# A change to a kernel

A Trainium2 kernel in raw Bass for eight cores. Each change is traced through the code before it is run; then its result is given, and at the end why.

## The inputs

From the reference program:

~~~python
kernel_name = 'mk_rec_standalone_d1_rec_r8_054f4d'
~~~

The reference program's inputs, by name, type and shape, before any split over the cores:

~~~text
r_sequence_ids: int32 [1024, 200]
r_retrieved_indices: int32 [1024, 50]
L0_rec_item_embeddings: float32 [12500, 512]
L0_rec_W_rec: float32 [512, 512]
L0_rec_b_rec: float32 [512]
L0_rec_gate_W: float32 [512, 1024]
L0_rec_gate_b: float32 [512]
L0_rec_proj_W: float32 [12500, 512]
L0_rec_proj_b: float32 [12500]
~~~

## The kernel

This version passes the check below.

~~~python
from contextlib import ExitStack
import concourse.bass as bass
from concourse import mybir
ACT = mybir.ActivationFunctionType
ALU = mybir.AluOpType
F32 = mybir.dt.float32
F32R = mybir.dt.float32r
BF16 = mybir.dt.bfloat16
I32 = mybir.dt.int32
U16 = mybir.dt.uint16
U8 = mybir.dt.uint8
FP8 = mybir.dt.float8e5
P = 128
CORES = 8
BATCH, SEQ, TOPK, ITEMS, HID = 1024, 200, 50, 12500, 512
ROWS = BATCH // CORES
KT = HID // P
HI = -(-(ITEMS + 1) // P)
TILE_HIST, TILE_RETR = SEQ // 2, TOPK // 2
TILE_IDS = TILE_HIST + TILE_RETR
LO_WORDS, HI_WORDS = P // 2, HI // 2
RETR_WEIGHT = 256
FP8_ONE, FP8_RETR_WEIGHT = 0x3C, 0x5C
NO_ITEM = 63 << 8
SIDE, DUP = 4, 4
GROUP_ROWS = 4 * [24] + [16, 8, 4, 4]
GROUP_FIRST = [sum(GROUP_ROWS[:g]) for g in range(len(GROUP_ROWS))]
GROUPS, G = len(GROUP_ROWS), max(GROUP_ROWS)
ONEHOTS = 4
ACT_GROUPS = 4
TABLE_ROWS = 8
TABLE_SPANS = [(g, r, min(r + TABLE_ROWS, GROUP_FIRST[g] + GROUP_ROWS[g]))
               for g in range(GROUPS) for r in range(GROUP_FIRST[g], GROUP_FIRST[g] + GROUP_ROWS[g], TABLE_ROWS)]
TABLES = len(TABLE_SPANS)
TABLE_SLOTS = 3
WARM_UP, BETWEEN, KEEP_BUSY = 31, {0: 4, 1: 4, 2: 4}, 5
NCOL = 512
NBLK = -(-ITEMS // NCOL)
LAST_COLS = ITEMS - (NBLK - 1) * NCOL
BIAS_P, BIAS_N = 125, 100
QUARTERS = 4
QUARTER = P // QUARTERS
BIAS_COLS = NBLK // QUARTERS * NCOL + LAST_COLS
E_UNITS = HI // 2
W_UNITS = NBLK * KT // 2
UNITS = E_UNITS + W_UNITS
RAW, EXTRA, PARTS = 16, 8, 4
TAIL = 2
COUNT_AT = 2
BIAS_STORE, BIAS_LOAD = 20, 36
GATE_AFTER = RAW - 1
EARLY_SPLITS, SPLIT_AT = 1, 1
STAGE = 3
STORES = [sum(i % STAGE == s for i in list(range(NBLK // 2)) + [NBLK // 2 - 1, NBLK // 2]) for s in range(STAGE)]
assert NBLK % QUARTERS == 1 and ROWS == P and TILE_IDS <= P and HI % 2 == 0 and BIAS_P * BIAS_N == ITEMS and TAIL < PARTS
assert SEQ < RETR_WEIGHT and TOPK < RETR_WEIGHT
assert 4 * EXTRA * 2 * HID <= 2 * G * ONEHOTS * 2 * (LO_WORDS + HI_WORDS)
EARLY = (2 * 2 * G * ONEHOTS * (LO_WORDS + HI_WORDS) + 2 * (LO_WORDS + SIDE * HI_WORDS + P + DUP * 2 * ROWS)
         + (2 * 4 + 5 * 2) * 2 * ROWS + 2 * HI * ROWS)
SPARE = EARLY - 4 * (EXTRA * 2 * HID + STAGE * 2 * NCOL + 2 * HID + 5 * KT * ROWS) - 2 * BIAS_COLS
def group_tables(g):
    return [i for i in range(TABLES) if TABLE_SPANS[i][0] == g]
def block_cols(n):
    return NCOL if n < NBLK - 1 else LAST_COLS
def raw_slot(u):
    if u < E_UNITS:
        return u % RAW
    w = (u - E_UNITS) % (RAW + EXTRA)
    return RAW + w if w < EXTRA else (E_UNITS + w - EXTRA) % RAW
def raw_before(u):
    return next((v for v in range(u - 1, -1, -1) if raw_slot(v) == raw_slot(u)), None)
def raw_loads(u):
    return sum(raw_slot(v) == raw_slot(u) for v in range(u + 1))
def load_order():
    order, w = [], E_UNITS
    for u in range(E_UNITS):
        order.append(u)
        if u == GATE_AFTER:
            order.append("gate")
        if u >= RAW + 4 and u % 4 == 0 and w < E_UNITS + EXTRA:
            order.append(w)
            w += 1
    return order + list(range(w, UNITS))
def build(nc, ids, emb, w_rec, b_rec, w_gate, b_gate, w_proj, b_proj, out):
    bias_dram = nc.dram_tensor("bias_dram", (3, ITEMS), BF16, kind="Internal").ap()
    with ExitStack() as ctx:
        def sb(name, shape, dt, stack=ctx):
            return stack.enter_context(nc.sbuf_tensor(name, shape, dt))
        def sem(name):
            return ctx.enter_context(nc.semaphore(name))
        raw = sb("raw", [P, RAW, 2 * HID], F32)
        high = sb("high", [P, PARTS, 2 * HID], F32R)
        low = sb("low", [P, PARTS, 2 * HID], F32R)
        weight = sb("weight", [P, PARTS, 2, 2, ROWS], F32R)
        ident = sb("ident", [P, P], F32)
        ones = sb("ones", [P, P], BF16)
        brec_sb = sb("brec_sb", [P, KT], F32)
        bgate_sb = sb("bgate_sb", [P, KT], F32)
        bias_sb = sb("bias_sb", [P, BIAS_N], F32)
        bias_part = sb("bias_part", [P, 3, BIAS_N], BF16)
        row_i = sb("row_i", [P, 1], I32)
        is_hist = sb("is_hist", [P, 1], F32)
        is_retr = sb("is_retr", [P, 1], F32)
        wrap = sb("wrap", [P, 1], F32)
        bad_hist = sb("bad_hist", [P, 1], F32)
        word_factor = sb("word_factor", [P, 1], F32)
        word_shift = sb("word_shift", [P, 1], F32)
        length = sb("length", [P, 1], F32)
        recip = sb("recip", [P, 1], F32)
        sigmoid_out = sb("sigmoid_out", [P, 1], F32)
        with ExitStack() as early:
            lo_word = sb("lo_word", [P, ONEHOTS, 2 * G, LO_WORDS], U16, early)
            hi_word = sb("hi_word", [P, ONEHOTS, 2 * G // SIDE, HI_WORDS, SIDE], U16, early)
            lo_ramp = sb("lo_ramp", [P, LO_WORDS], U16, early)
            hi_ramp = sb("hi_ramp", [P, HI_WORDS, SIDE], U16, early)
            column = sb("column", [P, P], U16, early)
            lo_runs = sb("lo_runs", [P, 2 * ROWS, DUP], U16, early)
            raw_ids = sb("raw_ids", [P, 2 * ROWS], I32, early)
            from_end = sb("from_end", [P, 2 * ROWS], F32, early)
            no_item = sb("no_item", [P, 2 * ROWS], BF16, early)
            mask = sb("mask", [P, 2, ROWS], BF16, early)
            item = sb("item", [P, 2 * ROWS], U16, early)
            lo_id = sb("lo_id", [P, 2 * ROWS], U16, early)
            hi_id = sb("hi_id", [P, 2 * ROWS], U16, early)
            counts = sb("counts", [P, HI, ROWS], U16, early)
        with ExitStack() as later:
            raw_extra = sb("raw_extra", [P, EXTRA, 2 * HID], F32, later)
            bias_row = sb("bias_row", [P, BIAS_COLS], BF16, later)
            stage = sb("stage", [P, STAGE, 2 * NCOL], F32, later)
            pooled = sb("pooled", [P, HID], F32, later)
            retr = sb("retr", [P, HID], F32, later)
            pooled_t = sb("pooled_t", [P, KT, ROWS], F32, later)
            retr_t = sb("retr_t", [P, KT, ROWS], F32, later)
            user = sb("user", [P, KT, ROWS], F32, later)
            gate = sb("gate", [P, KT, ROWS], F32, later)
            mix = sb("mix", [P, KT, ROWS], F32, later)
            sb("spare", [P, SPARE // 4], F32, later)
            wgate_sb = sb("wgate_sb", [P, 2 * KT, HID], F32, later)
            wrec_sb = sb("wrec_sb", [P, KT, HID], F32, later)
        mix_high, mix_low = (weight[:, slot, :, :, :].rearrange("p t w b -> p (t w) b") for slot in (0, 1))
        psum = ctx.enter_context(nc.psum_tensor("psum", [P, 8, 512], F32))
        hist_sum, retr_sum = psum[:, 0, :], psum[:, 1, :]
        table = psum[:, 2:8, :].rearrange("p (s c) (d n) -> p s (c d) n", s=TABLE_SLOTS, d=TABLE_ROWS // 2)
        valid_count = psum[:, 2, 0:1]
        pooled_turn = psum[:, 2:4, 0:2 * P].rearrange("p h (k b) -> p h k b", k=2)
        retr_turn = psum[:, 4, :].rearrange("p (k b) -> p k b", k=KT)
        user_sum = [psum[:, bank, 0:ROWS] for bank in (5, 6, 7, 0)]
        gate_sum = [psum[:, bank, 0:ROWS] for bank in (1, 2, 3, 4)]
        logits = [psum[:, bank, 0:NCOL] for bank in (5, 6, 7, 0, 1, 2, 3, 4)]
        def raw_of(u):
            s = raw_slot(u)
            return raw[:, s, :] if s < RAW else raw_extra[:, s - RAW, :]
        def width(u):
            return 2 * HID if u < E_UNITS else 2 * block_cols((u - E_UNITS) // 2)
        def cols_of(g):
            return slice(2 * GROUP_FIRST[g], 2 * (GROUP_FIRST[g] + GROUP_ROWS[g]))
        def sets_of(g):
            return 2 * GROUP_ROWS[g] // SIDE
        lo_bytes = lo_word.rearrange("p s c w -> p (s c w)").bitcast(FP8)\
            .rearrange("p (s c v) -> p s c v", s=ONEHOTS, v=P)
        hi_bytes = hi_word.rearrange("p s h j r -> p (s h j r)").bitcast(FP8)\
            .rearrange("p (s h j r c) -> p s h j r c", s=ONEHOTS, h=2 * G // SIDE, r=SIDE, c=2)
        count_bytes = counts.bitcast(U8).rearrange("p h (b c) -> p h c b", c=2)
        ids_loaded = sem("ids_loaded")
        small_loaded = sem("small_loaded")
        raw_loaded = [sem(f"raw_loaded{s}") for s in range(RAW + EXTRA)]
        weights_loaded = sem("weights_loaded")
        bias_stored = sem("bias_stored")
        bias_loaded = sem("bias_loaded")
        stored = [sem(f"stored{s}") for s in range(STAGE)]
        ramps_ready = sem("ramps_ready")
        dve_step = sem("dve_step")
        mask_ready = sem("mask_ready")
        lo_split = sem("lo_split")
        lo_spread = sem("lo_spread")
        hi_compared = sem("hi_compared")
        lo_compared = sem("lo_compared")
        late_hi_ready = sem("late_hi_ready")
        hi_ready = sem("hi_ready")
        lo_ready = sem("lo_ready")
        table_ready = sem("table_ready")
        table_taken = sem("table_taken")
        count_ready = sem("count_ready")
        length_ready = sem("length_ready")
        bias_ready = sem("bias_ready")
        high_ready = sem("high_ready")
        low_ready = sem("low_ready")
        hist_weight_ready = sem("hist_weight_ready")
        retr_weight_ready = sem("retr_weight_ready")
        early_weight_ready = sem("early_weight_ready")
        unit_used = sem("unit_used")
        hist_done = sem("hist_done")
        pooled_ready = sem("pooled_ready")
        pooled_turned = sem("pooled_turned")
        pooled_t_ready = sem("pooled_t_ready")
        retr_ready = sem("retr_ready")
        retr_turned = sem("retr_turned")
        retr_t_ready = sem("retr_t_ready")
        user_done = sem("user_done")
        user_ready = sem("user_ready")
        gate_done = sem("gate_done")
        gate_ready = sem("gate_ready")
        mix_ready = sem("mix_ready")
        block_taken = sem("block_taken")
        block = ctx.enter_context(nc.Block())
        @block.sync
        def _(sp):
            def load_unit(u):
                before = raw_before(u)
                if before is not None:
                    sp.wait_ge(low_ready, before + 1)
                elif raw_slot(u) >= RAW:
                    sp.wait_ge(unit_used, 1)
                src = emb[u] if u < E_UNITS else w_proj[u - E_UNITS]
                sp.dma_start(raw_of(u)[:, 0:width(u)], src[:, 0:width(u)]).then_inc(raw_loaded[raw_slot(u)], 16)
            sp.dma_start(raw_ids[:, :], ids).then_inc(ids_loaded, 16)
            for step in load_order():
                if step == "gate":
                    sp.dma_start(wgate_sb[:, :, :], w_gate).then_inc(weights_loaded, 16)
                    sp.dma_start(wrec_sb[:, :, :], w_rec).then_inc(weights_loaded, 16)
                else:
                    load_unit(step)
                    if step == RAW - 1:
                        sp.dma_start(brec_sb[:, :], b_rec).then_inc(small_loaded, 16)
                        sp.dma_start(bgate_sb[:, :], b_gate).then_inc(small_loaded, 16)
                        sp.dma_start(bias_sb[0:BIAS_P, :], b_proj).then_inc(small_loaded, 16)
        @block.gpsimd
        def _(pool):
            nc.gpsimd.iota(row_i[:, :], pattern=[[0, 1]], base=0, channel_multiplier=1).then_inc(ramps_ready, 1)
            nc.gpsimd.memset(ones[:, :], 1.0).then_inc(ramps_ready, 1)
            nc.gpsimd.iota(hi_ramp[:, :, :], pattern=[[2 * P, HI_WORDS], [0, SIDE]], base=P,
                           channel_multiplier=0).then_inc(ramps_ready, 1)
            nc.gpsimd.iota(lo_ramp[:, :], pattern=[[2, LO_WORDS]], base=1, channel_multiplier=0)\
                .then_inc(ramps_ready, 1)
            nc.gpsimd.iota(column[:, :], pattern=[[1, P]], base=0, channel_multiplier=0).then_inc(ramps_ready, 1)
        @block.scalar
        def _(act):
            def spread_lo(cols):
                nc.scalar.activation(lo_runs[:, cols, :],
                                     lo_id[:, cols].unsqueeze(2).broadcast_to([P, cols.stop - cols.start, DUP]),
                                     ACT.Copy).then_inc(lo_spread, 1)
            def take_table(i):
                _, first, stop = TABLE_SPANS[i]
                act.wait_ge(table_ready, i + 1)
                nc.scalar.activation(
                    counts[:, :, first:stop],
                    table[:, i % TABLE_SLOTS, 0:stop - first, 0:HI].rearrange("p b h -> p h b"),
                    ACT.Copy).then_inc(table_taken, 1)
            def hi_onehots(g):
                act.wait_ge(hi_compared, g + 1)
                words = hi_word[:, g % ONEHOTS, 0:sets_of(g)]
                nc.scalar.activation(words, words, ACT.Relu, scale=word_factor[:, :], bias=word_shift[:, :])\
                    .then_inc(hi_ready, 1)
            def retr_weight(u):
                nc.scalar.activation(weight[:, u % PARTS, :, 1, :], count_bytes[:, 2 * u:2 * u + 2, 1, :],
                                     ACT.Copy).then_inc(retr_weight_ready, 1)
            def split_high(u):
                act.wait_ge(raw_loaded[raw_slot(u)], 16 * raw_loads(u))
                if u >= PARTS:
                    act.wait_ge(unit_used, u - PARTS + 1)
                nc.scalar.activation(high[:, u % PARTS, 0:width(u)], raw_of(u)[:, 0:width(u)],
                                     ACT.Copy).then_inc(high_ready, 1)
            def store_bias():
                act.wait_ge(bias_ready, 1)
                act.dma_start(bias_dram.rearrange("j (p n) -> p j n", p=BIAS_P),
                              bias_part[0:BIAS_P, :, :]).then_inc(bias_stored, 16)
            def load_bias():
                act.wait_ge(bias_stored, 16)
                whole = bias_dram[:, 0:(NBLK - 1) * NCOL].rearrange("j (n c) -> j n c", c=NCOL)
                for r in range(QUARTERS):
                    act.dma_start(bias_row[QUARTER * r:QUARTER * r + 3, 0:NBLK // QUARTERS * NCOL],
                                  whole[:, r::QUARTERS, :]).then_inc(bias_loaded, 16)
                act.dma_start(bias_row[0:3, NBLK // QUARTERS * NCOL:], bias_dram[:, (NBLK - 1) * NCOL:])\
                    .then_inc(bias_loaded, 16)
            def take_logits(n):
                s, half = n // 2 % STAGE, n % 2
                act.wait_ge(unit_used, E_UNITS + (n + 1) * KT // 2)
                if n // 2 >= STAGE and half == 0:
                    act.wait_ge(stored[s], 16 * (n // 2 // STAGE))
                nc.scalar.activation(stage[:, s, half * NCOL:half * NCOL + block_cols(n)], logits[n % 8][:, 0:block_cols(n)],
                                     ACT.Copy).then_inc(block_taken, 1)
            def store(first, blocks):
                s = first // 2 % STAGE
                act.wait_ge(block_taken, first + blocks)
                half, cols = first % 2, sum(block_cols(n) for n in range(first, first + blocks))
                act.dma_start(out[:, first * NCOL:first * NCOL + cols],
                              stage[:, s, half * NCOL:half * NCOL + cols]).then_inc(stored[s], 16)
            act.wait_ge(ramps_ready, 2)
            nc.scalar.activation(sigmoid_out[:, :], ones[:, 0:1], ACT.Sigmoid)
            act.wait_ge(lo_split, 1)
            spread_lo(cols_of(0))
            spread_lo(slice(cols_of(0).stop, 2 * ROWS))
            for g in range(GROUPS):
                if g < ACT_GROUPS:
                    hi_onehots(g)
                if g > 0:
                    for i in group_tables(g - 1):
                        take_table(i)
                if g == SPLIT_AT:
                    for u in range(EARLY_SPLITS):
                        split_high(u)
            for i in group_tables(GROUPS - 1):
                take_table(i)
            act.wait_ge(table_taken, TABLES)
            for u in range(E_UNITS):
                if u >= EARLY_SPLITS:
                    split_high(u)
                    retr_weight(u)
                if u == BIAS_STORE:
                    store_bias()
                if u == BIAS_LOAD:
                    load_bias()
            split_high(E_UNITS)
            split_high(E_UNITS + 1)
            for half in range(2):
                act.wait_ge(pooled_turned, half + 1)
                nc.scalar.activation(pooled_t[:, 2 * half:2 * half + 2, :], pooled_turn[:, half, :, :],
                                     ACT.Copy).then_inc(pooled_t_ready, 1)
            act.wait_ge(unit_used, E_UNITS)
            nc.scalar.activation(retr[:, :], retr_sum, ACT.Copy, scale=1.0 / TOPK).then_inc(retr_ready, 1)
            act.wait_ge(small_loaded, 48)
            for o in range(KT):
                act.wait_ge(user_done, o + 1)
                nc.scalar.activation(user[:, o, :], user_sum[o], ACT.Identity,
                                     bias=brec_sb[:, o:o + 1]).then_inc(user_ready, 1)
                if o == 1:
                    act.wait_ge(retr_turned, 1)
                    nc.scalar.activation(retr_t[:, :, :], retr_turn, ACT.Copy).then_inc(retr_t_ready, 1)
            split_high(E_UNITS + 2)
            split_high(E_UNITS + 3)
            for o in range(KT):
                act.wait_ge(gate_done, o + 1)
                nc.scalar.activation(gate[:, o, :], gate_sum[o], ACT.Sigmoid,
                                     bias=bgate_sb[:, o:o + 1]).then_inc(gate_ready, 1)
            for n in range(NBLK):
                for w in (2 * n + PARTS, 2 * n + PARTS + 1):
                    if w < W_UNITS:
                        split_high(E_UNITS + w)
                    if w == 2 * n + PARTS and n >= 2 and n % 2 == 0 and n < NBLK - 1:
                        store(n - 2, 2)
                take_logits(n)
                if n >= NBLK - 3:
                    store(n, 1)
            for s in range(STAGE):
                act.wait_ge(stored[s], 16 * STORES[s])
        @block.vector
        def _(dve):
            steps = [0]
            def then(ins):
                steps[0] += 1
                ins.then_inc(dve_step, 1)
                dve.wait_ge(dve_step, steps[0])
            def find_items():
                dve.wait_ge(ids_loaded, 16)
                nc.vector.tensor_scalar(from_end[:, :], raw_ids[:, :], 0.0, wrap[:, :], ALU.is_lt, ALU.mult)\
                    .then_inc(dve_step, 1)
                nc.vector.tensor_scalar(no_item[:, :], raw_ids[:, :], 0.0, bad_hist[:, :], ALU.is_equal, ALU.mult)
                steps[0] += 1
                dve.wait_ge(dve_step, steps[0])
                then(nc.vector.scalar_tensor_tensor(raw_ids[:, :], raw_ids[:, :], is_retr[:, :], from_end[:, :],
                                                    ALU.add, ALU.add))
                then(nc.vector.scalar_tensor_tensor(item[:, :], raw_ids[:, :], float(ITEMS), no_item[:, :],
                                                    ALU.min, ALU.max))
            def split_items():
                nc.vector.tensor_scalar(lo_id[:, :], item[:, :], P - 1, None, ALU.bitwise_and).then_inc(lo_split, 1)
                then(nc.vector.tensor_scalar(hi_id[:, :], item[:, :], -P & 0x3FFF, None, ALU.bitwise_and))
            def count_ids():
                nc.vector.tensor_scalar(mask[:, :, :].rearrange("p t (s r) -> p s t r", r=SIDE),
                                        raw_ids[:, :].rearrange("p (s t r) -> p s t r", t=2, r=SIDE),
                                        0.0, None, ALU.not_equal).then_inc(mask_ready, 1)
            def compare_hi(g):
                if g >= ONEHOTS:
                    dve.wait_ge(table_ready, group_tables(g - ONEHOTS)[-1] + 1)
                shape = [P, sets_of(g), HI_WORDS, SIDE]
                ids = hi_id[:, cols_of(g)].rearrange("p (s r) -> p s r", r=SIDE)
                nc.vector.tensor_tensor(hi_word[:, g % ONEHOTS, 0:sets_of(g)],
                                        hi_ramp[:, :, :].unsqueeze(1).broadcast_to(shape),
                                        ids.unsqueeze(2).broadcast_to(shape), ALU.bitwise_xor)\
                    .then_inc(hi_compared, 1)
            def compare_lo(g):
                dve.wait_ge(lo_spread, 1 if g == 0 else 2)
                cols = cols_of(g)
                shape = [P, cols.stop - cols.start, LO_WORDS // DUP, DUP]
                nc.vector.tensor_tensor(
                    lo_word[:, g % ONEHOTS, 0:cols.stop - cols.start, :].rearrange("p c (a b) -> p c a b", b=DUP),
                    lo_ramp[:, :].rearrange("p (a b) -> p a b", b=DUP).unsqueeze(1).broadcast_to(shape),
                    lo_runs[:, cols, :].unsqueeze(2).broadcast_to(shape), ALU.bitwise_xor).then_inc(lo_compared, 1)
            def hi_onehots(g):
                dve.wait_ge(hi_compared, g + 1)
                words = hi_word[:, g % ONEHOTS, 0:sets_of(g)]
                nc.vector.tensor_scalar(words, words, word_factor[:, :], word_shift[:, :], ALU.mult, ALU.add)\
                    .then_inc(late_hi_ready, 1)
            def lo_onehots(g):
                dve.wait_ge(lo_compared, g + 1)
                words = lo_word[:, g % ONEHOTS, 0:2 * GROUP_ROWS[g], :]
                nc.vector.tensor_scalar(words, words, float(-255 * FP8_ONE), float(FP8_ONE << 8), ALU.mult, ALU.add)\
                    .then_inc(lo_ready, 1)
            def hist_weight(u):
                if u >= PARTS:
                    dve.wait_ge(high_ready, u + 1)
                nc.vector.tensor_copy(weight[:, u % PARTS, :, 0, :], count_bytes[:, 2 * u:2 * u + 2, 0, :])\
                    .then_inc(hist_weight_ready, 1)
            def split_low(u):
                dve.wait_ge(high_ready, u + 1)
                nc.vector.tensor_tensor(low[:, u % PARTS, 0:width(u)], raw_of(u)[:, 0:width(u)],
                                        high[:, u % PARTS, 0:width(u)].bitcast(F32), ALU.subtract)\
                    .then_inc(low_ready, 1)
            def split_bias():
                dve.wait_ge(small_loaded, 48)
                whole, parts = bias_sb[0:BIAS_P, :], bias_part[0:BIAS_P, :, :]
                then(nc.vector.tensor_copy(parts[:, 0, :], whole))
                then(nc.vector.tensor_tensor(whole, whole, parts[:, 0, :], ALU.subtract))
                then(nc.vector.tensor_copy(parts[:, 1, :], whole))
                then(nc.vector.tensor_tensor(whole, whole, parts[:, 1, :], ALU.subtract))
                nc.vector.tensor_copy(parts[:, 2, :], whole).then_inc(bias_ready, 1)
            dve.wait_ge(ramps_ready, 1)
            then(nc.vector.tensor_scalar(is_hist[:, :], row_i[:, :], float(TILE_HIST), None, ALU.is_lt))
            then(nc.vector.tensor_scalar(wrap[:, :], is_hist[:, :], float(-ITEMS), float(ITEMS), ALU.mult, ALU.add))
            nc.vector.tensor_scalar(is_retr[:, :], is_hist[:, :], -1.0, 1.0, ALU.mult, ALU.add)
            nc.vector.tensor_scalar(bad_hist[:, :], is_hist[:, :], float(NO_ITEM), None, ALU.mult)
            then(nc.vector.tensor_scalar(word_shift[:, :], is_hist[:, :], float((FP8_ONE - FP8_RETR_WEIGHT) << 8),
                                         float(FP8_RETR_WEIGHT << 8), ALU.mult, ALU.add))
            then(nc.vector.tensor_scalar(word_factor[:, :], word_shift[:, :], -255 / 256 / P, None, ALU.mult))
            find_items()
            split_items()
            dve.wait_ge(ramps_ready, 4)
            compare_hi(0)
            for g in range(GROUPS):
                compare_lo(g)
                if g >= ACT_GROUPS:
                    hi_onehots(g)
                if g + 1 < GROUPS:
                    compare_hi(g + 1)
                lo_onehots(g)
            for u in range(EARLY_SPLITS):
                split_low(u)
            dve.wait_ge(table_taken, TABLES)
            for u in range(E_UNITS):
                hist_weight(u)
                if u < EARLY_SPLITS:
                    nc.vector.tensor_copy(weight[:, u % PARTS, :, 1, :], count_bytes[:, 2 * u:2 * u + 2, 1, :])\
                        .then_inc(early_weight_ready, 1)
                else:
                    split_low(u)
                if u == COUNT_AT:
                    count_ids()
                    dve.wait_ge(ramps_ready, 5)
                    nc.vector.tensor_tensor(ident[:, :], column[:, :], row_i[:, :].broadcast_to([P, P]),
                                            ALU.is_equal)
                if u == COUNT_AT + 4:
                    dve.wait_ge(count_ready, 1)
                    then(nc.vector.tensor_scalar(length[:, :], valid_count, 1.0, None, ALU.max))
                    nc.vector.reciprocal(recip[:, :], length[:, :]).then_inc(length_ready, 1)
                if u == BIAS_STORE - 4:
                    split_bias()
            split_low(E_UNITS)
            split_low(E_UNITS + 1)
            dve.wait_ge(hist_done, 1)
            dve.wait_ge(length_ready, 1)
            for half in range(2):
                cols = slice(half * HID // 2, (half + 1) * HID // 2)
                nc.vector.tensor_scalar(pooled[:, cols], hist_sum[:, cols], recip[:, :], None, ALU.mult)\
                    .then_inc(pooled_ready, 1)
            dve.wait_ge(retr_t_ready, 1)
            for o in range(KT):
                dve.wait_ge(user_ready, o + 1)
                nc.vector.tensor_tensor(mix[:, o, :], user[:, o, :], retr_t[:, o, :], ALU.subtract)\
                    .then_inc(dve_step, 1)
            steps[0] += KT
            split_low(E_UNITS + 2)
            split_low(E_UNITS + 3)
            dve.wait_ge(dve_step, steps[0])
            for o in range(KT):
                dve.wait_ge(gate_ready, o + 1)
                then(nc.vector.tensor_tensor(mix[:, o, :], mix[:, o, :], gate[:, o, :], ALU.mult))
                then(nc.vector.tensor_tensor(mix[:, o, :], mix[:, o, :], retr_t[:, o, :], ALU.add))
                then(nc.vector.tensor_copy(mix_high[:, o, :], mix[:, o, :]))
                nc.vector.tensor_tensor(mix_low[:, o, :], mix[:, o, :], mix_high[:, o, :].bitcast(F32),
                                        ALU.subtract).then_inc(mix_ready, 1)
            for u in range(E_UNITS + PARTS, UNITS):
                split_low(u)
        @block.tensor
        def _(pe):
            def make_tables(g):
                pe.wait_ge(lo_ready, g + 1)
                if g < ACT_GROUPS:
                    pe.wait_ge(hi_ready, g + 1)
                else:
                    pe.wait_ge(late_hi_ready, g - ACT_GROUPS + 1)
                for i in group_tables(g):
                    if i >= TABLE_SLOTS:
                        pe.wait_ge(table_taken, i - TABLE_SLOTS + 1)
                    for row in range(*TABLE_SPANS[i][1:]):
                        b, j = row - GROUP_FIRST[g], row - TABLE_SPANS[i][1]
                        for t in range(2):
                            half, r = 2 * (b // SIDE) + t, b % SIDE
                            last = nc.tensor.matmul(table[:, i % TABLE_SLOTS, j, 0:HI],
                                                    lo_bytes[0:TILE_IDS, g % ONEHOTS, half * SIDE + r, :],
                                                    hi_bytes[0:TILE_IDS, g % ONEHOTS, half, :, r, :],
                                                    start=t == 0, stop=t == 1)
                    last.then_inc(table_ready, 1)
            def sum_unit(u, which):
                if which == 1:
                    if u < EARLY_SPLITS:
                        pe.wait_ge(early_weight_ready, u + 1)
                    else:
                        pe.wait_ge(retr_weight_ready, u - EARLY_SPLITS + 1)
                to = (hist_sum, retr_sum)[which]
                for t in range(2):
                    tile = 2 * u + t
                    for part in (high, low):
                        last = nc.tensor.matmul(
                            to, weight[:, u % PARTS, t, which, :],
                            part[:, u % PARTS, t * HID:(t + 1) * HID],
                            start=tile == 0 and part is high, stop=tile == HI - 1 and part is low)
                return last
            def add_bias(first):
                for n in range(first, min(first + QUARTERS, NBLK)):
                    if n >= len(logits):
                        pe.wait_ge(block_taken, n - len(logits) + 1)
                    rows = slice(QUARTER * (n % QUARTERS), QUARTER * (n % QUARTERS) + 3)
                    col = n // QUARTERS * NCOL
                    nc.tensor.matmul(logits[n % 8][:, 0:block_cols(n)], ones[rows, :],
                                     bias_row[rows, col:col + block_cols(n)], start=True, stop=False)
            def keep_busy(times):
                for _ in range(times):
                    nc.tensor.matmul(hist_sum.rearrange("p (a b) -> p a b", b=P), ones[:, :],
                                     ones[:, :].unsqueeze(1).broadcast_to([P, HID // P, P]), start=True, stop=True)
            pe.wait_ge(ramps_ready, 2)
            keep_busy(WARM_UP)
            for g in range(GROUPS):
                make_tables(g)
                keep_busy(BETWEEN.get(g, 0))
            keep_busy(KEEP_BUSY)
            pe.wait_ge(table_taken, TABLES)
            for u in range(E_UNITS - TAIL):
                pe.wait_ge(low_ready, u + 1)
                pe.wait_ge(hist_weight_ready, u + 1)
                sum_unit(u, 0)
                sum_unit(u, 1).then_inc(unit_used, 1)
                if u == COUNT_AT + 2:
                    pe.wait_ge(mask_ready, 1)
                    nc.tensor.matmul(valid_count, mask[0:TILE_HIST, 0, :], ones[0:TILE_HIST, 0:1], start=True, stop=False)
                    nc.tensor.matmul(valid_count, mask[0:TILE_HIST, 1, :], ones[0:TILE_HIST, 0:1], start=False, stop=True)\
                        .then_inc(count_ready, 1)
            for u in range(E_UNITS - TAIL, E_UNITS):
                pe.wait_ge(low_ready, u + 1)
                pe.wait_ge(hist_weight_ready, u + 1)
                last = sum_unit(u, 0)
            last.then_inc(hist_done, 1)
            for u in range(E_UNITS - TAIL, E_UNITS - 1):
                sum_unit(u, 1).then_inc(unit_used, 1)
            for k in range(KT):
                pe.wait_ge(pooled_ready, k // 2 + 1)
                last = nc.tensor.transpose(pooled_turn[:, k // 2, k % 2, :], pooled[:, k * P:(k + 1) * P], ident[:, :])
                if k % 2 == 1:
                    last.then_inc(pooled_turned, 1)
            sum_unit(E_UNITS - 1, 1).then_inc(unit_used, 1)
            pe.wait_ge(weights_loaded, 32)
            pe.wait_ge(pooled_t_ready, 2)
            for o in range(KT):
                for k in range(KT):
                    last = nc.tensor.matmul(user_sum[o], wrec_sb[:, k, o * P:(o + 1) * P], pooled_t[:, k, :],
                                            start=k == 0, stop=k == KT - 1)
                last.then_inc(user_done, 1)
                if o == 0:
                    pe.wait_ge(retr_ready, 1)
                    for k in range(KT):
                        last = nc.tensor.transpose(retr_turn[:, k, :], retr[:, k * P:(k + 1) * P], ident[:, :])
                    last.then_inc(retr_turned, 1)
            pe.wait_ge(retr_t_ready, 1)
            for o in range(KT):
                for k in range(KT):
                    nc.tensor.matmul(gate_sum[o], wgate_sb[:, KT + k, o * P:(o + 1) * P], retr_t[:, k, :],
                                     start=k == 0, stop=False)
            for o in range(KT):
                for k in range(KT):
                    if o == 0:
                        pe.wait_ge(user_ready, k + 1)
                    last = nc.tensor.matmul(gate_sum[o], wgate_sb[:, k, o * P:(o + 1) * P], user[:, k, :],
                                            start=False, stop=k == KT - 1)
                last.then_inc(gate_done, 1)
            pe.wait_ge(bias_loaded, 16 * (QUARTERS + 1))
            add_bias(0)
            for n in range(NBLK):
                if n % QUARTERS == QUARTERS // 2:
                    add_bias(n + QUARTERS // 2)
                cols, to = block_cols(n), logits[n % 8][:, 0:block_cols(n)]
                for k in range(KT):
                    u, t = E_UNITS + (n * KT + k) // 2, k % 2
                    if n == 0:
                        pe.wait_ge(mix_ready, k + 1)
                    pe.wait_ge(low_ready, u + 1)
                    w_high, w_low = (part[:, u % PARTS, t * cols:(t + 1) * cols] for part in (high, low))
                    nc.tensor.matmul(to, mix_high[:, k, :], w_high, start=False, stop=False)
                    nc.tensor.matmul(to, mix_high[:, k, :], w_low, start=False, stop=False)
                    last = nc.tensor.matmul(to, mix_low[:, k, :], w_high, start=False, stop=k == KT - 1)
                    if t == 1:
                        last.then_inc(unit_used, 1)
def kernel(**inputs):
    import numpy as np
    import concourse.bacc as bacc
    from concourse.bass_utils import run_bass_kernel_spmd
    x = {k: np.asarray(v) for k, v in inputs.items()}
    seq, retr = x["r_sequence_ids"], x["r_retrieved_indices"]
    ids = np.zeros((2, P, BATCH), seq.dtype)
    ids[:, :TILE_HIST] = seq.T.reshape(2, TILE_HIST, BATCH)
    ids[:, TILE_HIST:TILE_IDS] = retr.T.reshape(2, TILE_RETR, BATCH)
    ids = ids.reshape(2, P, CORES, ROWS // SIDE, SIDE).transpose(2, 1, 3, 0, 4).reshape(CORES, P, 2 * ROWS)
    emb = x["L0_rec_item_embeddings"]
    emb_p = np.zeros((HI * P, HID), emb.dtype)
    emb_p[0] = emb[0]
    emb_p[1:1 + ITEMS] = emb
    emb_p = np.ascontiguousarray(emb_p.reshape(E_UNITS, 2, P, HID).transpose(0, 2, 1, 3)).reshape(E_UNITS, P, 2 * HID)
    w_rec = np.ascontiguousarray(x["L0_rec_W_rec"].T.reshape(KT, P, HID).transpose(1, 0, 2))
    w_gate = np.ascontiguousarray(x["L0_rec_gate_W"].T.reshape(2 * KT, P, HID).transpose(1, 0, 2))
    w_t = x["L0_rec_proj_W"].T.reshape(2, 2, P, ITEMS).transpose(0, 2, 1, 3)
    w_proj = np.zeros((W_UNITS, P, 2 * NCOL), w_t.dtype)
    for n in range(NBLK):
        cols = block_cols(n)
        w_proj[2 * n:2 * n + 2, :, :2 * cols] = w_t[..., n * NCOL:n * NCOL + cols].reshape(2, P, 2 * cols)
    shared = {
        "emb": emb_p, "w_rec": w_rec,
        "b_rec": np.ascontiguousarray(x["L0_rec_b_rec"].reshape(KT, P).T), "w_gate": w_gate,
        "b_gate": np.ascontiguousarray(x["L0_rec_gate_b"].reshape(KT, P).T), "w_proj": w_proj,
        "b_proj": np.ascontiguousarray(x["L0_rec_proj_b"].reshape(BIAS_P, BIAS_N)),
    }
    arrays = [{"ids": np.ascontiguousarray(ids[c]), **shared} for c in range(CORES)]
    nc = bacc.Bacc("TRN2", target_bir_lowering=False, num_devices=CORES)
    args = [nc.dram_tensor(n, a.shape, mybir.dt.from_np(a.dtype), kind="ExternalInput").ap()
            for n, a in arrays[0].items()]
    out = nc.dram_tensor("logits", (ROWS, ITEMS), F32, kind="ExternalOutput").ap()
    build(nc, *args, out)
    r = run_bass_kernel_spmd(nc, arrays, core_ids=list(range(CORES)))
    return np.concatenate([r.results[c]["logits"] for c in range(CORES)], axis=0)
~~~

## The check

Each version is built for the chip and then run in the instruction-level simulator with its race detector on. The run must end, and the outputs must be finite and agree with the reference within bounds. A version can fail by a data race, a semaphore race, a deadlock, NaN or inf, wrong values, a read of memory that it has not written, or a refusal by the build. The simulator fills memory that was never written with NaN and refuses most reads of bytes that still belong to an earlier tile.

## Change 1, to the kernel above

~~~diff
--- before.py
+++ after.py
@@ -37,22 +37,24 @@
 NCOL = 512
 NBLK = -(-ITEMS // NCOL)
 LAST_COLS = ITEMS - (NBLK - 1) * NCOL
-BIAS_P, BIAS_N = 125, 100
 QUARTERS = 4
 QUARTER = P // QUARTERS
 BIAS_COLS = NBLK // QUARTERS * NCOL + LAST_COLS
+BIAS_ROWS = QUARTER * (QUARTERS - 1) + 3
 E_UNITS = HI // 2
 W_UNITS = NBLK * KT // 2
 UNITS = E_UNITS + W_UNITS
 RAW, EXTRA, PARTS = 16, 8, 4
 TAIL = 2
 COUNT_AT = 2
-BIAS_STORE, BIAS_LOAD = 20, 36
+BIAS_LOAD, BIAS_PIECE = 21, 1024
+BIAS_PIECES = NBLK // QUARTERS * NCOL // BIAS_PIECE + 1
+BIAS_CUTS = range(14, 14 + 4 * 2 * BIAS_PIECES, 4)
 GATE_AFTER = RAW - 1
 EARLY_SPLITS, SPLIT_AT = 1, 1
 STAGE = 3
 STORES = [sum(i % STAGE == s for i in list(range(NBLK // 2)) + [NBLK // 2 - 1, NBLK // 2]) for s in range(STAGE)]
-assert NBLK % QUARTERS == 1 and ROWS == P and TILE_IDS <= P and HI % 2 == 0 and BIAS_P * BIAS_N == ITEMS and TAIL < PARTS
+assert NBLK % QUARTERS == 1 and ROWS == P and TILE_IDS <= P and HI % 2 == 0 and TAIL < PARTS
 assert SEQ < RETR_WEIGHT and TOPK < RETR_WEIGHT
 assert 4 * EXTRA * 2 * HID <= 2 * G * ONEHOTS * 2 * (LO_WORDS + HI_WORDS)
 EARLY = (2 * 2 * G * ONEHOTS * (LO_WORDS + HI_WORDS) + 2 * (LO_WORDS + SIDE * HI_WORDS + P + DUP * 2 * ROWS)
@@ -82,7 +84,6 @@
             w += 1
     return order + list(range(w, UNITS))
 def build(nc, ids, emb, w_rec, b_rec, w_gate, b_gate, w_proj, b_proj, out):
-    bias_dram = nc.dram_tensor("bias_dram", (3, ITEMS), BF16, kind="Internal").ap()
     with ExitStack() as ctx:
         def sb(name, shape, dt, stack=ctx):
             return stack.enter_context(nc.sbuf_tensor(name, shape, dt))
@@ -96,8 +97,9 @@
         ones = sb("ones", [P, P], BF16)
         brec_sb = sb("brec_sb", [P, KT], F32)
         bgate_sb = sb("bgate_sb", [P, KT], F32)
-        bias_sb = sb("bias_sb", [P, BIAS_N], F32)
-        bias_part = sb("bias_part", [P, 3, BIAS_N], BF16)
+        row_j = sb("row_j", [P, 1], I32)
+        beyond = sb("beyond", [P, 2], F32)
+        last_bias = sb("last_bias", [P, LAST_COLS], F32)
         row_i = sb("row_i", [P, 1], I32)
         is_hist = sb("is_hist", [P, 1], F32)
         is_retr = sb("is_retr", [P, 1], F32)
@@ -138,6 +140,7 @@
             wgate_sb = sb("wgate_sb", [P, 2 * KT, HID], F32, later)
             wrec_sb = sb("wrec_sb", [P, KT, HID], F32, later)
         mix_high, mix_low = (weight[:, slot, :, :, :].rearrange("p t w b -> p (t w) b") for slot in (0, 1))
+        whole_bias = stage.rearrange("p s c -> p (s c)")
         psum = ctx.enter_context(nc.psum_tensor("psum", [P, 8, 512], F32))
         hist_sum, retr_sum = psum[:, 0, :], psum[:, 1, :]
         table = psum[:, 2:8, :].rearrange("p (s c) (d n) -> p s (c d) n", s=TABLE_SLOTS, d=TABLE_ROWS // 2)
@@ -147,6 +150,13 @@
         user_sum = [psum[:, bank, 0:ROWS] for bank in (5, 6, 7, 0)]
         gate_sum = [psum[:, bank, 0:ROWS] for bank in (1, 2, 3, 4)]
         logits = [psum[:, bank, 0:NCOL] for bank in (5, 6, 7, 0, 1, 2, 3, 4)]
+        def bias_piece(piece):
+            first = piece * BIAS_PIECE
+            if piece < BIAS_PIECES - 1:
+                whole = whole_bias[0:BIAS_ROWS, first:first + BIAS_PIECE]
+            else:
+                whole = last_bias[0:3, :]
+            return bias_row[0:whole.shape[0], first:first + whole.shape[1]], whole
         def raw_of(u):
             s = raw_slot(u)
             return raw[:, s, :] if s < RAW else raw_extra[:, s - RAW, :]
@@ -165,7 +175,10 @@
         small_loaded = sem("small_loaded")
         raw_loaded = [sem(f"raw_loaded{s}") for s in range(RAW + EXTRA)]
         weights_loaded = sem("weights_loaded")
-        bias_stored = sem("bias_stored")
+        ident_ready = sem("ident_ready")
+        bias_cleared = sem("bias_cleared")
+        bias_rounded = sem("bias_rounded")
+        bias_cut = sem("bias_cut")
         bias_loaded = sem("bias_loaded")
         stored = [sem(f"stored{s}") for s in range(STAGE)]
         ramps_ready = sem("ramps_ready")
@@ -182,7 +195,6 @@
         table_taken = sem("table_taken")
         count_ready = sem("count_ready")
         length_ready = sem("length_ready")
-        bias_ready = sem("bias_ready")
         high_ready = sem("high_ready")
         low_ready = sem("low_ready")
         hist_weight_ready = sem("hist_weight_ready")
@@ -213,6 +225,15 @@
                     sp.wait_ge(unit_used, 1)
                 src = emb[u] if u < E_UNITS else w_proj[u - E_UNITS]
                 sp.dma_start(raw_of(u)[:, 0:width(u)], src[:, 0:width(u)]).then_inc(raw_loaded[raw_slot(u)], 16)
+            def load_bias():
+                sp.wait_ge(bias_cleared, 1)
+                blocks = b_proj[0:(NBLK - 1) * NCOL].rearrange("(n c) -> n c", c=NCOL)
+                for r in range(QUARTERS):
+                    of = blocks[r::QUARTERS, :].unsqueeze(0)
+                    sp.dma_start(whole_bias[QUARTER * r:QUARTER * r + 3, :].rearrange("p (n c) -> p n c", c=NCOL),
+                                 of.broadcast_to([3, NBLK // QUARTERS, NCOL])).then_inc(bias_loaded, 16)
+                sp.dma_start(last_bias[0:3, :],
+                             b_proj[(NBLK - 1) * NCOL:].unsqueeze(0).broadcast_to([3, LAST_COLS])).then_inc(bias_loaded, 16)
             sp.dma_start(raw_ids[:, :], ids).then_inc(ids_loaded, 16)
             for step in load_order():
                 if step == "gate":
@@ -220,10 +241,11 @@
                     sp.dma_start(wrec_sb[:, :, :], w_rec).then_inc(weights_loaded, 16)
                 else:
                     load_unit(step)
+                    if step == BIAS_LOAD:
+                        load_bias()
                     if step == RAW - 1:
                         sp.dma_start(brec_sb[:, :], b_rec).then_inc(small_loaded, 16)
                         sp.dma_start(bgate_sb[:, :], b_gate).then_inc(small_loaded, 16)
-                        sp.dma_start(bias_sb[0:BIAS_P, :], b_proj).then_inc(small_loaded, 16)
         @block.gpsimd
         def _(pool):
             nc.gpsimd.iota(row_i[:, :], pattern=[[0, 1]], base=0, channel_multiplier=1).then_inc(ramps_ready, 1)
@@ -233,6 +255,16 @@
             nc.gpsimd.iota(lo_ramp[:, :], pattern=[[2, LO_WORDS]], base=1, channel_multiplier=0)\
                 .then_inc(ramps_ready, 1)
             nc.gpsimd.iota(column[:, :], pattern=[[1, P]], base=0, channel_multiplier=0).then_inc(ramps_ready, 1)
+            pool.wait_ge(count_ready, 1)
+            pool.wait_ge(ident_ready, 1)
+            nc.gpsimd.memset(whole_bias, 0.0).then_inc(bias_cleared, 1)
+            pool.wait_ge(bias_loaded, 16 * (QUARTERS + 1))
+            for part in range(3):
+                for piece in range(BIAS_PIECES):
+                    if part > 0:
+                        pool.wait_ge(bias_cut, BIAS_PIECES * (part - 1) + piece + 1)
+                    rounded, whole = bias_piece(piece)
+                    nc.gpsimd.tensor_copy(rounded, whole).then_inc(bias_rounded, 1)
         @block.scalar
         def _(act):
             def spread_lo(cols):
@@ -260,18 +292,6 @@
                     act.wait_ge(unit_used, u - PARTS + 1)
                 nc.scalar.activation(high[:, u % PARTS, 0:width(u)], raw_of(u)[:, 0:width(u)],
                                      ACT.Copy).then_inc(high_ready, 1)
-            def store_bias():
-                act.wait_ge(bias_ready, 1)
-                act.dma_start(bias_dram.rearrange("j (p n) -> p j n", p=BIAS_P),
-                              bias_part[0:BIAS_P, :, :]).then_inc(bias_stored, 16)
-            def load_bias():
-                act.wait_ge(bias_stored, 16)
-                whole = bias_dram[:, 0:(NBLK - 1) * NCOL].rearrange("j (n c) -> j n c", c=NCOL)
-                for r in range(QUARTERS):
-                    act.dma_start(bias_row[QUARTER * r:QUARTER * r + 3, 0:NBLK // QUARTERS * NCOL],
-                                  whole[:, r::QUARTERS, :]).then_inc(bias_loaded, 16)
-                act.dma_start(bias_row[0:3, NBLK // QUARTERS * NCOL:], bias_dram[:, (NBLK - 1) * NCOL:])\
-                    .then_inc(bias_loaded, 16)
             def take_logits(n):
                 s, half = n // 2 % STAGE, n % 2
                 act.wait_ge(unit_used, E_UNITS + (n + 1) * KT // 2)
@@ -306,10 +326,6 @@
                 if u >= EARLY_SPLITS:
                     split_high(u)
                     retr_weight(u)
-                if u == BIAS_STORE:
-                    store_bias()
-                if u == BIAS_LOAD:
-                    load_bias()
             split_high(E_UNITS)
             split_high(E_UNITS + 1)
             for half in range(2):
@@ -318,7 +334,7 @@
                                      ACT.Copy).then_inc(pooled_t_ready, 1)
             act.wait_ge(unit_used, E_UNITS)
             nc.scalar.activation(retr[:, :], retr_sum, ACT.Copy, scale=1.0 / TOPK).then_inc(retr_ready, 1)
-            act.wait_ge(small_loaded, 48)
+            act.wait_ge(small_loaded, 32)
             for o in range(KT):
                 act.wait_ge(user_done, o + 1)
                 nc.scalar.activation(user[:, o, :], user_sum[o], ACT.Identity,
@@ -405,14 +421,12 @@
                 nc.vector.tensor_tensor(low[:, u % PARTS, 0:width(u)], raw_of(u)[:, 0:width(u)],
                                         high[:, u % PARTS, 0:width(u)].bitcast(F32), ALU.subtract)\
                     .then_inc(low_ready, 1)
-            def split_bias():
-                dve.wait_ge(small_loaded, 48)
-                whole, parts = bias_sb[0:BIAS_P, :], bias_part[0:BIAS_P, :, :]
-                then(nc.vector.tensor_copy(parts[:, 0, :], whole))
-                then(nc.vector.tensor_tensor(whole, whole, parts[:, 0, :], ALU.subtract))
-                then(nc.vector.tensor_copy(parts[:, 1, :], whole))
-                then(nc.vector.tensor_tensor(whole, whole, parts[:, 1, :], ALU.subtract))
-                nc.vector.tensor_copy(parts[:, 2, :], whole).then_inc(bias_ready, 1)
+            def cut_bias(step):
+                part, piece = divmod(step, BIAS_PIECES)
+                dve.wait_ge(bias_rounded, step + 1)
+                rounded, whole = bias_piece(piece)
+                nc.vector.scalar_tensor_tensor(whole, rounded, beyond[0:whole.shape[0], part:part + 1], whole,
+                                               ALU.mult, ALU.add).then_inc(bias_cut, 1)
             dve.wait_ge(ramps_ready, 1)
             then(nc.vector.tensor_scalar(is_hist[:, :], row_i[:, :], float(TILE_HIST), None, ALU.is_lt))
             then(nc.vector.tensor_scalar(wrap[:, :], is_hist[:, :], float(-ITEMS), float(ITEMS), ALU.mult, ALU.add))
@@ -446,13 +460,18 @@
                     count_ids()
                     dve.wait_ge(ramps_ready, 5)
                     nc.vector.tensor_tensor(ident[:, :], column[:, :], row_i[:, :].broadcast_to([P, P]),
-                                            ALU.is_equal)
+                                            ALU.is_equal).then_inc(ident_ready, 1)
                 if u == COUNT_AT + 4:
                     dve.wait_ge(count_ready, 1)
                     then(nc.vector.tensor_scalar(length[:, :], valid_count, 1.0, None, ALU.max))
                     nc.vector.reciprocal(recip[:, :], length[:, :]).then_inc(length_ready, 1)
-                if u == BIAS_STORE - 4:
-                    split_bias()
+                if u == COUNT_AT + 1:
+                    then(nc.vector.tensor_scalar(row_j[:, :], row_i[:, :], QUARTER - 1, None, ALU.bitwise_and))
+                    for part in range(2):
+                        then(nc.vector.tensor_scalar(beyond[:, part:part + 1], row_j[:, :], float(part + 1), -1.0,
+                                                     ALU.is_ge, ALU.mult))
+                if u in BIAS_CUTS:
+                    cut_bias(BIAS_CUTS.index(u))
             split_low(E_UNITS)
             split_low(E_UNITS + 1)
             dve.wait_ge(hist_done, 1)
@@ -515,7 +534,7 @@
                             start=tile == 0 and part is high, stop=tile == HI - 1 and part is low)
                 return last
             def add_bias(first):
-                for n in range(first, min(first + QUARTERS, NBLK)):
+                for n in range(first, first + QUARTERS + (first + QUARTERS == NBLK - 1)):
                     if n >= len(logits):
                         pe.wait_ge(block_taken, n - len(logits) + 1)
                     rows = slice(QUARTER * (n % QUARTERS), QUARTER * (n % QUARTERS) + 3)
@@ -580,10 +599,10 @@
                     last = nc.tensor.matmul(gate_sum[o], wgate_sb[:, k, o * P:(o + 1) * P], user[:, k, :],
                                             start=False, stop=k == KT - 1)
                 last.then_inc(gate_done, 1)
-            pe.wait_ge(bias_loaded, 16 * (QUARTERS + 1))
+            pe.wait_ge(bias_rounded, 3 * BIAS_PIECES)
             add_bias(0)
             for n in range(NBLK):
-                if n % QUARTERS == QUARTERS // 2:
+                if n % QUARTERS == QUARTERS // 2 and n + QUARTERS < NBLK:
                     add_bias(n + QUARTERS // 2)
                 cols, to = block_cols(n), logits[n % 8][:, 0:block_cols(n)]
                 for k in range(KT):
@@ -623,7 +642,7 @@
         "emb": emb_p, "w_rec": w_rec,
         "b_rec": np.ascontiguousarray(x["L0_rec_b_rec"].reshape(KT, P).T), "w_gate": w_gate,
         "b_gate": np.ascontiguousarray(x["L0_rec_gate_b"].reshape(KT, P).T), "w_proj": w_proj,
-        "b_proj": np.ascontiguousarray(x["L0_rec_proj_b"].reshape(BIAS_P, BIAS_N)),
+        "b_proj": np.ascontiguousarray(x["L0_rec_proj_b"]),
     }
     arrays = [{"ids": np.ascontiguousarray(ids[c]), **shared} for c in range(CORES)]
     nc = bacc.Bacc("TRN2", target_bir_lowering=False, num_devices=CORES)
~~~

### Trace

1. Hunks in order.
 - Constants: `BIAS_P/BIAS_N` go; `BIAS_ROWS` = 32*3+3 = 99, `BIAS_PIECE` = 1024, `BIAS_PIECES` = 3072/1024+1 = 4, `BIAS_CUTS` = range(14, 46, 4), 8 entries.
 - `bias_dram`, `bias_sb`, `bias_part` go; `row_j`, `beyond`, `last_bias` come; `whole_bias` is a view of `stage`.
 - `bias_piece` is new. Semaphores `bias_stored`, `bias_ready` go; `ident_ready`, `bias_cleared`, `bias_rounded`, `bias_cut` come.
 - SP gets `load_bias` after unit 21; the `small_loaded` total falls to 32.
 - Pool gets a memset and 12 copies. ACT loses `store_bias` and `load_bias`.
 - DVE: `split_bias` becomes `cut_bias`; `row_j` and `beyond` are computed at u=3; the ident write increments `ident_ready`.
 - PE: `add_bias` ranges change and the wait is now on `bias_rounded`. Host: `b_proj` is one-dimensional.

2. Shapes. NBLK = 25 and LAST_COLS = 212. `stage` is [P, 3, 1024] fp32, so `whole_bias` has 3072 columns = 6 blocks of 512. `bias_row` has 3284 columns. Pieces 0..2 cover columns 0..3071 on rows 0..98. Piece 3 covers 3072..3283 on rows 0..2, matching `last_bias[0:3, :]`. The widths agree. Outer space: 400+600 bytes go, 4+8+848 come, so it shrinks.

3. Which early bytes does `stage` cover? Later offsets: `raw_extra` 0..32768, `bias_row` ..39336, `stage` ..51648. Early offsets: `lo_word` ..24576, `hi_word` ..43392, `lo_ramp` ..43520, `hi_ramp` ..43912, `column` ..44192, `lo_runs` ..46240, `raw_ids` ..47264, `from_end` ..48288, `no_item` ..48800, `mask` ..49312, `item` ..49824, `lo_id` ..50336, `hi_id` ..50848, then `counts`. `stage` therefore overlaps `hi_word`, all the small ones, and the first 800 bytes of `counts`, which are h = 0..3, units 0 and 1.

4. Can the pool memset run before a reader of those bytes? It follows `pool.wait_ge(count_ready, 1)` and `pool.wait_ge(ident_ready, 1)`. `count_ready` is on the second `valid_count` matmul, after unit 4 on PE. PE had then waited for `hist_weight_ready` 5, `early_weight_ready` 1 and `retr_weight_ready` 4, so both engines have read `counts` for units 0..4. That matmul also waited for `mask_ready`, covering the `raw_ids` read, and it reads `mask` itself. The Trainium skill's TensorE page says matmuls start and complete in program order, so every table matmul reading `hi_word` has finished. `lo_runs`, `hi_id` and the ramps were read by compares that PE awaited through `lo_ready` and `hi_ready`/`late_hi_ready`. `lo_id` was read before `lo_spread`. `column`, read in the ident compare, is covered by `ident_ready`. `row_i` lies outside the shared region.

5. Pool copies into `bias_row` (32768..39336) land in old `hi_word` bytes; the same two waits precede them in program order.

6. Bias DMA. `sp.wait_ge(bias_cleared, 1)` orders memset before DMA. The destination for r=3 is rows 96..98, viewed [3, 6, 512]. The source is `b_proj[0:12288]` as [24, 512], step 4 from r gives [6, 512], broadcast to [3, 6, 512]: equal shapes. The source repeats, the destination does not; the DMA page of the Trainium skill permits a repeated source. Five DMAs add 80; Pool waits for 80, the full total, so partial engine counts cannot satisfy it.

7. Is there a cycle through SP? Unit 21 waits `low_ready` 6, and unit 49, placed after unit 20, waits `unit_used` 1. Then `load_bias` waits for Pool, which needs unit 4 on PE and u=2 on DVE: both need only loaded units. DVE blocks first at u=14 in `cut_bias(0)`, after `split_low(14)`, past `low_ready` 6. Units up to 21 were issued by then. No cycle forms.

8. Pool and DVE handshake. Step 0 (u=14): DVE waits `bias_rounded` 1 and rewrites piece 0 of `whole`. Pool copy part 1 piece 0 waits `bias_cut` 1. Step 4 (u=30): DVE waits `bias_rounded` 5, the part 1 piece 0 copy. Step 7 (u=42): waits 8. Pool's last copy, part 2 piece 3, waits 4*1+3+1 = 8. Total copies 12, cuts 8. Each overwrite of `rounded` follows the cut that read it, and each overwrite of `whole` follows the copy that read it. Each counter has one producing engine.

9. Are the values right? `row_j` = row & 31. `beyond[:, 0]` = -1 where row_j ≥ 1, `beyond[:, 1]` = -1 where row_j ≥ 2, otherwise zero. Row 32r keeps b and holds bf16(b). Row 32r+1 is reduced once and holds the second part. Row 32r+2 is reduced twice and holds the third. Rows between are zero from the memset, so they stay finite and written. `last_bias` is read only on its three loaded rows.

10. Operand rules. The `scalar_tensor_tensor` inputs `rounded`, `whole` and `beyond` all start at partition 0, so the quadrant hazard on the VectorE page does not arise. Pool touches SBUF only. `bitwise_and` takes int32 in and out with integer immediate 31. `beyond` is written through `then`, as is `row_j`, so each dependent read has a wait. `scalar_tensor_tensor` updates `whole` at identical addresses.

11. Reuse of `stage` for logits. `take_logits(0)` waits `unit_used` 51, and PE reached that only after `bias_rounded` 12, which implies all 8 cuts and the last Pool read. The same wait orders the `bias_row` writes before PE reads them. The former `bias_loaded` wait is no longer needed by PE.

12. `add_bias`: first=0 gives 0..3; n=2 gives 4..7; n=6, 10, 14 give 8..19. At n=18, first=20 and 24 == 24, so 20..24. n=22 is skipped since 26 < 25 fails. Every block is added once. Block 24 waits `block_taken` 17, freeing `logits[0]` of block 16. ACT's `split_high` calls at n=16 need block 16's units only, all issued before n=18, so it reaches `take_logits(16)`. Block 24 uses rows 0..2 and column 3072, as `bias_piece(3)` filled.

13. Removed waits: `small_loaded` 48 becomes 32, with exactly two DMAs. DVE no longer reads that semaphore. `dve_step` counts stay matched because the new instructions use `then` or their own semaphore.

14. Weighing: no fault was met. The riskiest new access is the memset of `whole_bias` over `counts`, `mask` and `column`; it is closed by `pool.wait_ge(count_ready, 1)` with `pool.wait_ge(ident_ready, 1)`. The forecast is a pass, with small doubt over builder checks on the int32 mask and one-dimensional DRAM view.

Verdict before the run: it passes the check (chance of passing: 88 in 100).

### Result

The version passed the check.

## Why change 1 passed

A near version failed with a data race:

~~~text
RaceCondition: Single-core race (core 0)
WRITE(pooled) without proper synchronization with prior op READ(counts) which is Activation instruction #29, but this WRITE is only synchronized with Activation instructions through #28.
Prior Instruction I-334 : ACT Activation out=[dt.float32r@weight_set+1152:[[2048, 128], [256, 2], [1, 128]]] in=[dt.uint8@counts_set+1025:[[25088, 128], [2, 256]], 0, 1, 0] func=ActivationFunctionType.Copy  update:S[retr_weight_ready]++1
Current Instruction I-255 :  PL Memset out=[dt.float32@pooled_set:[[512, 128], [1, 212]]] mode=Const constant=0  update:S[bias_cleared]++1
~~~

From that version to this one:

~~~diff
--- before.py
+++ after.py
@@ -100,4 +100,5 @@
         row_j = sb("row_j", [P, 1], I32)
         beyond = sb("beyond", [P, 2], F32)
+        last_bias = sb("last_bias", [P, LAST_COLS], F32)
         row_i = sb("row_i", [P, 1], I32)
         is_hist = sb("is_hist", [P, 1], F32)
@@ -140,5 +141,5 @@
             wrec_sb = sb("wrec_sb", [P, KT, HID], F32, later)
         mix_high, mix_low = (weight[:, slot, :, :, :].rearrange("p t w b -> p (t w) b") for slot in (0, 1))
-        whole_bias, last_bias = stage.rearrange("p s c -> p (s c)"), pooled[:, 0:LAST_COLS]
+        whole_bias = stage.rearrange("p s c -> p (s c)")
         psum = ctx.enter_context(nc.psum_tensor("psum", [P, 8, 512], F32))
         hist_sum, retr_sum = psum[:, 0, :], psum[:, 1, :]
@@ -226,5 +227,5 @@
                 sp.dma_start(raw_of(u)[:, 0:width(u)], src[:, 0:width(u)]).then_inc(raw_loaded[raw_slot(u)], 16)
             def load_bias():
-                sp.wait_ge(bias_cleared, 2)
+                sp.wait_ge(bias_cleared, 1)
                 blocks = b_proj[0:(NBLK - 1) * NCOL].rearrange("(n c) -> n c", c=NCOL)
                 for r in range(QUARTERS):
@@ -255,8 +256,7 @@
                 .then_inc(ramps_ready, 1)
             nc.gpsimd.iota(column[:, :], pattern=[[1, P]], base=0, channel_multiplier=0).then_inc(ramps_ready, 1)
-            pool.wait_ge(unit_used, 1)
+            pool.wait_ge(count_ready, 1)
             pool.wait_ge(ident_ready, 1)
             nc.gpsimd.memset(whole_bias, 0.0).then_inc(bias_cleared, 1)
-            nc.gpsimd.memset(last_bias, 0.0).then_inc(bias_cleared, 1)
             pool.wait_ge(bias_loaded, 16 * (QUARTERS + 1))
             for part in range(3):
~~~

The riskiest access is `nc.gpsimd.memset(whole_bias, 0.0)`. `whole_bias` is `stage`, which shares bytes with `hi_word`, the small id buffers, `mask`, `column` and the first 800 bytes of `counts`. `pool.wait_ge(count_ready, 1)` keeps it right. That count comes from the second `valid_count` matmul, issued after unit 4, so the `mask` reads and the `counts` reads of units 0 to 4 are over. `pool.wait_ge(ident_ready, 1)` covers `column`.

The near version waited for `unit_used` 1 and `ident_ready` 1, and placed `last_bias` in `pooled[:, 0:LAST_COLS]`. Those bytes lie at 800 to 1647 of `counts`. The message names the ACT read at `counts` byte 1025, whose output offset 1152 is slot 2, `which` 1: it is `retr_weight(2)`. Unit 0 does not order it. `ident_ready` follows `split_low(2)`, which proves only `split_high(2)`, the ACT instruction just before it; that fits "only synchronized with Activation instructions through #28". The version here gives `last_bias` its own buffer and drops its memset, which by itself removes the reported overlap, and it also waits for unit 4.

The old wait also left `mask` unprotected against the first memset, likely a second race (not run). The rule is from the code and the message: the memset needs a wait implying every earlier reader of the shared bytes.

On a chip. No chip run of this version is shown, and a pass in the simulator leaves that open.

The trace in hindsight. The forecast was right. Step 4 decided it, with the byte map of step 3. It found that `count_ready` implies `retr_weight_ready` 4, which is the retr weights of units 1 to 4, and so includes the read that the near version raced with. Recounted: `stage` ends at byte 51648 and `counts` starts at 50848, giving 800 bytes; 12 copies, 8 cuts, 80 counts of `bias_loaded`; block 24 waits for `block_taken` 17. The result settles the doubts of step 14: the build takes the int32 mask and the one-dimensional `b_proj` view.

To carry over. When a change puts an early write into bytes shared with another phase's buffers, map the bytes and list their readers on every engine. Then check that the wait before the write implies the last of them, here unit 4 rather than unit 0.
